# Splitting the edge-pass z operand into high and low float32r parts for the mix product of the last pass

A Trainium2 kernel in raw Bass, reviewed for correctness before it was run.

## The reference

~~~python
import numpy as np
import jax
import jax.numpy as jnp
def _softmax(x, axis=-1):
    return jax.nn.softmax(x, axis=axis)
def _gelu(x):
    return jax.nn.gelu(x, approximate=True)
def _silu(x):
    return jax.nn.silu(x)
def _sigmoid(x):
    return jax.nn.sigmoid(x)
def _layernorm(x, axis=-1, eps=1e-05):
    m = jnp.mean(x, axis=axis, keepdims=True)
    v = jnp.var(x, axis=axis, keepdims=True)
    return (x - m) / jnp.sqrt(v + eps)
def _scatter_add(tgt, idx, src, axis=0):
    return tgt.at[idx].add(src)
def _segment_sum(src, seg, n):
    return jax.ops.segment_sum(src, seg, n)
kernel_name = 'mk_gnn_resnorm_d2_gnn_r64_eb349b'
def setup_inputs(seed: int=0):
    np.random.seed(seed)
    _w = jnp.asarray
    def _rec_inputs():
        import jax
        import jax.numpy as jnp
        _gk = jax.random.key(seed)
        x = -0.0003713 + 1 * jax.random.normal(jax.random.fold_in(_gk, 1), (50000, 256), jnp.float32)
        src = jax.random.randint(jax.random.fold_in(_gk, 2), (12500,), 0, 50000, jnp.int32)
        dst = jnp.minimum((50000 * jax.random.uniform(jax.random.fold_in(_gk, 3), (12500,)) ** 2.0).astype(jnp.int32), 49999)
        _o = jnp.argsort(dst, stable=True)
        src = src[_o]
        dst = dst[_o]
        edge_attr_64 = -8.4373e-05 + 1.00001 * jax.random.normal(jax.random.fold_in(_gk, 12), (12500, 64), jnp.float32)
        edge_weight = jax.random.uniform(jax.random.fold_in(_gk, 14), (12500,), jnp.float32, 0.0, 0.999998)
        node_type_100 = jax.random.randint(jax.random.fold_in(_gk, 15), (50000,), 0, 100, jnp.int32)
        return (x, src, dst, edge_attr_64, edge_weight, node_type_100)
    x, src, dst, edge_attr_64, edge_weight, node_type_100 = _rec_inputs()
    def _L0_gnn_setup():
        import jax, jax.numpy as jnp
        import numpy as np
        N = 50000
        M = 12500
        H = 8
        DK = 32
        DV = 32
        DE = 256
        INV_SQRT_DK = float(1.0 / np.sqrt(DK))
        key = jax.random.key(seed)
        k0, k1, k2, k3 = jax.random.split(key, 4)
        x = jax.random.normal(k0, (N, DE), dtype=jnp.float32)
        edge_index = jax.random.randint(k1, (2, M), 0, N, dtype=jnp.int64)
        qkv_out = (2 * DK + DV) * H
        W_qkv = jax.random.normal(k2, (qkv_out, DE), dtype=jnp.float32) / np.sqrt(DE).astype(np.float32)
        b_qkv = jnp.zeros((qkv_out,), dtype=jnp.float32)
        W_ff = jax.random.normal(k3, (DE, DV * H), dtype=jnp.float32) / np.sqrt(DV * H).astype(np.float32)
        b_ff = jnp.zeros((DE,), dtype=jnp.float32)
        return {'x': x, 'edge_index': edge_index, 'W_qkv': W_qkv, 'b_qkv': b_qkv, 'W_ff': W_ff, 'b_ff': b_ff}
    _L0_gnn_all = _L0_gnn_setup()
    _L0_gnn_in = {k: v for k, v in _L0_gnn_all.items() if k in ('W_qkv', 'b_qkv', 'W_ff', 'b_ff')}
    del _L0_gnn_all
    def _L1_gnn_setup():
        import jax, jax.numpy as jnp
        import numpy as np
        N = 50000
        E = 12500
        C = 256
        RBF = 64
        NUM_SPECIES = 100
        CUTOFF = 5.0
        key = jax.random.key(seed)
        ks = jax.random.split(key, 10)
        node_z = jax.random.randint(ks[0], (N,), 0, NUM_SPECIES)
        node_feats = jax.random.normal(ks[1], (N, C), dtype=jnp.float32)
        senders = jax.random.randint(ks[2], (E,), 0, N)
        receivers = jnp.sort(jax.random.randint(ks[3], (E,), 0, N))
        edge_weight = jax.random.uniform(ks[4], (E,), dtype=jnp.float32)
        edge_feats = jax.random.normal(ks[5], (E, RBF), dtype=jnp.float32)
        embed_table = jax.random.normal(ks[6], (NUM_SPECIES, C), dtype=jnp.float32)
        lim_dp = float(np.sqrt(6.0 / (RBF + C)))
        W_dist = jax.random.uniform(ks[7], (RBF, C), minval=-lim_dp, maxval=lim_dp, dtype=jnp.float32)
        b_dist = jnp.zeros((C,), dtype=jnp.float32)
        lim_cb = float(np.sqrt(6.0 / (2 * C + C)))
        W_comb = jax.random.uniform(ks[8], (2 * C, C), minval=-lim_cb, maxval=lim_cb, dtype=jnp.float32)
        b_comb = jnp.zeros((C,), dtype=jnp.float32)
        return {'node_z': node_z, 'node_feats': node_feats, 'senders': senders, 'receivers': receivers, 'edge_weight': edge_weight, 'edge_feats': edge_feats, 'embed_table': embed_table, 'W_dist': W_dist, 'b_dist': b_dist, 'W_comb': W_comb, 'b_comb': b_comb}
    _L1_gnn_all = _L1_gnn_setup()
    _L1_gnn_in = {k: v for k, v in _L1_gnn_all.items() if k in ('embed_table', 'W_dist', 'b_dist', 'W_comb', 'b_comb')}
    del _L1_gnn_all
    return {'x': x, 'src': src, 'dst': dst, 'edge_attr_64': edge_attr_64, 'edge_weight': edge_weight, 'node_type_100': node_type_100, 'L0_gnn_W_qkv': _L0_gnn_in['W_qkv'], 'L0_gnn_b_qkv': _L0_gnn_in['b_qkv'], 'L0_gnn_W_ff': _L0_gnn_in['W_ff'], 'L0_gnn_b_ff': _L0_gnn_in['b_ff'], 'L1_gnn_embed_table': _L1_gnn_in['embed_table'], 'L1_gnn_W_dist': _L1_gnn_in['W_dist'], 'L1_gnn_b_dist': _L1_gnn_in['b_dist'], 'L1_gnn_W_comb': _L1_gnn_in['W_comb'], 'L1_gnn_b_comb': _L1_gnn_in['b_comb']}
def reference(x, src, dst, edge_attr_64, edge_weight, node_type_100, L0_gnn_W_qkv, L0_gnn_b_qkv, L0_gnn_W_ff, L0_gnn_b_ff, L1_gnn_embed_table, L1_gnn_W_dist, L1_gnn_b_dist, L1_gnn_W_comb, L1_gnn_b_comb):
    import jax
    import jax.numpy as jnp
    def _L0_gnn_ref(x, edge_index, W_qkv, b_qkv, W_ff, b_ff):
        import jax, jax.numpy as jnp
        import numpy as np
        N = 50000
        M = 12500
        H = 8
        DK = 32
        DV = 32
        DE = 256
        INV_SQRT_DK = float(1.0 / np.sqrt(DK))
        senders, receivers = (edge_index[0], edge_index[1])
        qkv = x @ W_qkv.T + b_qkv
        Q = qkv[:, :DK * H].reshape(N, H, DK)
        K = qkv[:, DK * H:2 * DK * H].reshape(N, H, DK)
        V = qkv[:, 2 * DK * H:].reshape(N, H, DV)
        att = jnp.einsum('mhd,mhd->mh', Q[receivers], K[senders]) * INV_SQRT_DK
        seg_max = jax.ops.segment_max(att, receivers, num_segments=N)
        e = jnp.exp(att - jax.lax.stop_gradient(seg_max)[receivers])
        denom = jax.ops.segment_sum(e, receivers, num_segments=N)[receivers]
        attention = jnp.where(denom > 0, e / denom, jnp.zeros_like(e))
        out = jax.ops.segment_sum(attention[:, :, None] * V[senders], receivers, num_segments=N)
        return out.reshape(N, H * DV) @ W_ff.T + b_ff
    def _L1_gnn_ref(node_z, node_feats, senders, receivers, edge_weight, edge_feats, embed_table, W_dist, b_dist, W_comb, b_comb):
        import jax, jax.numpy as jnp
        import numpy as np
        N = 50000
        E = 12500
        C = 256
        RBF = 64
        NUM_SPECIES = 100
        CUTOFF = 5.0
        cut = 0.5 * (jnp.cos(edge_weight * jnp.pi / CUTOFF) + 1.0)
        cut = cut * (edge_weight < CUTOFF).astype(jnp.float32)
        W = (edge_feats @ W_dist + b_dist) * cut[:, None]
        x_j = embed_table[node_z][senders]
        msgs = x_j * W
        agg = jax.ops.segment_sum(msgs, receivers, num_segments=node_feats.shape[0])
        out = jnp.concatenate([node_feats, agg], axis=1) @ W_comb + b_comb
        return out
    edge_index = jnp.stack([src, dst])
    x = _layernorm(x + _L0_gnn_ref(x, edge_index, L0_gnn_W_qkv, L0_gnn_b_qkv, L0_gnn_W_ff, L0_gnn_b_ff), axis=-1)
    x = _layernorm(x + _L1_gnn_ref(node_type_100, x, src, dst, edge_weight, edge_attr_64, L1_gnn_embed_table, L1_gnn_W_dist, L1_gnn_b_dist, L1_gnn_W_comb, L1_gnn_b_comb), axis=-1)
    return x
_drawn_inputs = setup_inputs
def setup_inputs(seed=0):
    import zlib
    import numpy as np
    out = dict(_drawn_inputs(seed))
    spreads = {'L0_gnn_b_qkv': (0.0, 0.296),
     'L0_gnn_b_ff': (0.0, 0.1),
     'L1_gnn_b_dist': (0.0, 0.324),
     'L1_gnn_b_comb': (0.0, 0.1)}
    factors = {'edge_weight': 8.0}
    for name, (base, spread) in spreads.items():
        noise = np.random.default_rng([zlib.crc32(name.encode()), seed]).standard_normal(out[name].shape)
        drawn = base * np.exp(spread * noise) if base else spread * noise
        out[name] = jnp.asarray(drawn.astype(out[name].dtype))
    for name, factor in factors.items():
        out[name] = (out[name] * factor).astype(out[name].dtype)
    return out
~~~

## The kernel before

This version passed the check below.

Parts that the change does not touch are left out, as marked.

~~~python
from contextlib import ExitStack
import concourse.bass as bass
from concourse import mybir
import numpy as np
P = 128
ALU = mybir.AluOpType
ACT = mybir.ActivationFunctionType
AX = mybir.AxisListType
F32 = mybir.dt.float32
BF16 = mybir.dt.bfloat16
I32 = mybir.dt.int32
F32R = mybir.dt.float32r
EPS = 1e-5
FAR = 1.0e30
SKIP = float(1 << 20)
CUTOFF = 5.0
def after(eng, sem, count):
    if count > 0:
        eng.wait_ge(sem, count)
def build(nc, x, src, dst, attr, weight, ntype, w_qkv, b_qkv, w_ff, b_ff, table, w_dist, b_dist, w_comb, b_comb, out):
    N, D = x.shape
    E, RBF = attr.shape
    SPECIES = table.shape[0]
    DC = D // P
    HD = 32
    HPC = P // HD
    SCALE = float(1.0 / np.sqrt(HD))
    ROWS = 4
    STEP = P * ROWS
    SLOTS = 4
    G = -(-N // STEP)
    REST = N - (G - 1) * STEP
    REST_J = 3
    REST_P = REST // REST_J
    assert REST_P * REST_J == REST and REST_P % 16 == 0 and REST_P <= P and G % 2 == 0
    EB = 2 * P
    B = -(-E // EB)
    T = 2 * B
    FULL_T, REST_E = divmod(E, P)
    TL = 7
    NCH = T // TL
    CH = TL * P
    H8 = D // HD
    RC = NCH * H8
    assert NCH * TL == T and RC <= P
    CHUNKS = 10
    CHUNK = E // CHUNKS
    assert CHUNK * CHUNKS == E
    assert T == FULL_T + 1 and B % 2 == 1 and T <= P
    LEAD = 9
    AFTER = LEAD + B
    ctx = ExitStack()
    def sb(name, shape, dt=F32):
        return ctx.enter_context(nc.sbuf_tensor(name, shape, dt))
    def sem(name):
        return ctx.enter_context(nc.semaphore(name))
    def sems(name):
        return [sem(f"{name}{i}") for i in range(2)]
    ps = ctx.enter_context(nc.psum_tensor("ps", [P, 8, 512], F32))
    def bank(k):
        return ps[:, k, :].rearrange("p (c n) -> p c n", c=2)
    ident = sb("ident", [P, P])
# ... lines 63 to 78 left out
    w_raw = raw.enter_context(nc.sbuf_tensor("w_raw", [P, 3 * DC + DC, D], F32))
# ... lines 80 to 105 left out
    zT = whole.enter_context(nc.sbuf_tensor("zT", [P, 2, DC, ROWS * P], F32))
    whole.close()
    z_hi = sb("z_hi", [P, 2, DC, ROWS * P], F32R)
    mix_hi, mix_lo = (sb(n, [P, DC, D], F32R) for n in ("mix_hi", "mix_lo"))
    stat = sb("stat", [P, SLOTS, ROWS, 6])
    mv = sb("mv", [P, SLOTS, ROWS, 2])
# ... lines 112 to 131 left out
    def so(name, shape, dt=F32):
        return sorting.enter_context(nc.sbuf_tensor(name, shape, dt))
# ... lines 134 to 146 left out
    def sx(name, shape, dt=F32):
        return softmax.enter_context(nc.sbuf_tensor(name, shape, dt))
    same_c, next_c, first_c, last_c, neg_a, neg_b = (sx(n, [RC, CH]) for n in ("same_c", "next_c", "first_c", "last_c", "neg_a", "neg_b"))
    run_c, seg_c, ex_c, a_c = (sx(n, [RC, CH]) for n in ("run_c", "seg_c", "ex_c", "a_c"))
    softmax.close()
    last_pass = ExitStack()
    def lp(name, shape, dt=F32):
        return last_pass.enter_context(nc.sbuf_tensor(name, shape, dt))
    atc = lp("atc", [P, 2, RBF + 1])
    atT = lp("atT", [RBF + 1, EB])
    hot = lp("hot", [P, EB], F32R)
    emb, msg = (lp(n, [P, 2, EB]) for n in ("emb", "msg"))
    ev, num, zeT = (lp(n, [P, 2, 2, EB]) for n in ("ev", "num", "zeT"))
    agg = lp("agg", [P, 3, 2, EB])
    est = lp("est", [P, 2, 6])
    emv = lp("emv", [P, 2, 2])
    esd1, er1, ess, esd2, er2 = (lp(n, [P, 2]) for n in ("esd1", "er1", "ess", "esd2", "er2"))
    t2 = lp("t2", [P, 2, D])
    ye, oe = (lp(n, [P, 2, 2, D]) for n in ("ye", "oe"))
    ejunk = lp("ejunk", [P, 2, D])
    last_pass.close()
    xs, xd = (sb(n, [P, 2, 2, D]) for n in ("xs", "xd"))
    xs_hi, xs_lo, xd_hi, xd_lo = (sb(n, [P, 2, EB], F32R) for n in ("xs_hi", "xs_lo", "xd_hi", "xd_lo"))
    xdT, vT = (sb(n, [P, 2, 2, EB]) for n in ("xdT", "vT"))
    qr, kr = (sb(n, [P, 2, EB]) for n in ("qr", "kr"))
    prod = sb("prod", [P, 2 * D])
    rest = sb("rest", [P, 13 * D])
    s_w = sem("weights_landed")
    s_rows = sem("edge_rows_landed")
    s_pad = sem("pads_set")
    s_const = sem("constants_set")
    s_lane = sem("lane_ready")
    s_id = sem("ident_ready")
    s_wchain = sem("weight_arithmetic")
    s_cm = sem("column_mean_ready")
    s_wready = sem("mix_weights_ready")
    s_wtp = sem("weight_transposed")
    s_wtc = sem("weight_copied")
    s_ef = sem("edge_rows_float")
    s_ep = sem("edge_columns_transposed")
    s_ec = sem("edge_columns_copied")
    s_sin = sem("cosine_ready")
    s_echain = sem("edge_arithmetic")
    s_idx = sem("edge_indices_ready")
    s_hs = sem("constants_cleared")
# ... lines 192 to 267 left out
    STEPS = ("flag0", "flag1", "flags", "running_maximum", "chunk_maximum", "flag_rows", "link0", "link1", "link2", "links", "far_links",
# ... lines 269 to 275 left out
    c_out = sem("attention_stored")
    l_ev = sems("values_and_attention_landed")
    l_x = sems("receiver_columns_landed")
    l_s = sems("same_receiver_landed")
    e_tb = sems("types_landed")
    e_at = sems("attributes_landed")
    e_sc = sems("scatter_landed")
    e_ev = sem("weighted_values_ready")
    e_num = sem("attention_sums_ready")
    e_atc = sem("attributes_scaled")
    e_atp = sem("attributes_transposed")
    e_atT = sem("attributes_copied")
    e_hot = sem("onehot_ready")
    e_embp = sem("embedding_product")
    e_emb = sem("embedding_copied")
    e_wdp = sem("filter_product")
    e_msg = sem("messages_ready")
    e_agg = sem("aggregate_ready")
    e_ffp = sem("ff_product")
    e_z = sem("edge_z_ready")
    e_zp = sem("edge_z_transposed")
    e_st = sem("edge_stats")
    e_mv = sem("edge_moments")
    e_s1 = sem("edge_std1")
    e_r1 = sem("edge_rstd1")
    e_mixp = sem("mix_product")
    e_aggp = sem("aggregate_product")
    e_t2 = sem("aggregate_term_copied")
    e_y = sem("edge_y_ready")
    e_ss = sem("edge_squares_summed")
    e_s2 = sem("edge_std2")
    e_r2 = sem("edge_rstd2")
    e_oe = sem("edge_output_ready")
    src_o = nc.dram_tensor("src_o", [E], I32).ap()
    dst_o = nc.dram_tensor("dst_o", [E], I32).ap()
    weight_o = nc.dram_tensor("weight_o", [E], F32).ap()
    attr_o = nc.dram_tensor("attr_o", [E, RBF], F32).ap()
    type_rows = nc.dram_tensor("type_rows", [T * P], F32).ap()
    xd_o = nc.dram_tensor("xd_o", [B, P, 2 * EB], F32).ap()
    v_o = nc.dram_tensor("v_o", [B, P, 2 * EB], F32).ap()
    a_o = nc.dram_tensor("a_o", [H8, T * P], F32).ap()
    same_o = nc.dram_tensor("same_o", [T * P], F32).ap()
    block = ctx.enter_context(nc.Block())
# ... lines 319 to 336 left out
    def lows(g):
        return DC * min(max(g - LEAD, 0), B)
    def flat(a):
        return a.rearrange("p c n -> p (c n)")
    def own(eng, passed):
        eng.sem_inc(passed, 1)
    A, AB, C = 5, slice(5, 7), 7
    @block.sync
    def _(sp):
# ... lines 346 to 393 left out
        def attributes():
            with sp.If(sp.value_load(unsorted[0:1, 0:1], min_val=0, max_val=E) < 2):
                sp.dma_start(attr_o, attr).then_inc(o_attr, 16)
        def row(a, lo, hi):
            return a[lo:hi].rearrange("(a n) -> a n", a=1)
        def chunk_load(t):
# ... lines 400 to 407 left out
        def keep_values(b):
            par = b % 2
            sp.wait_ge(e_v, 2 * (b + 1))
            sp.dma_start(v_o[b], flat(vT[:, par])).then_inc(e_vo[par], 16)
        def keep_receivers(b):
            par = b % 2
            sp.wait_ge(e_xdc, b + 1)
            sp.dma_start(xd_o[b], flat(xdT[:, par])).then_inc(e_xdo[par], 16)
        def same_store(t):
            sp.wait_ge(c_mask, 1)
# ... lines 418 to 431 left out
        def value_load(n):
            par = n % 2
            after(sp, e_ev, n - 1)
            sp.dma_start(flat(v2[:, par]), v_o[n]).then_inc(l_ev[par], 16)
        def attention_load(n):
            par = n % 2
# ... lines 438 to 445 left out
        def receiver_load(n):
            par = n % 2
            after(sp, e_z, 2 * (n - 1))
            sp.dma_start(flat(xd2[:, par]), xd_o[n]).then_inc(l_x[par], 16)
        sp.wait_ge(o_done, 1)
        sp.wait_ge(o_copied, 16 * 3)
# ... lines 452 to 514 left out
    def _(pool):
# ... lines 516 to 528 left out
        def move(t, e0):
# ... lines 530 to 537 left out
            for to, a in ((src_o.rearrange("(n a) -> n a", a=1), m_src), (dst_o.rearrange("(n a) -> n a", a=1), m_dst),
                          (weight_o.rearrange("(n a) -> n a", a=1), m_wgt), (attr_o, m_attr)):
                pool.indirect_dma_start(to, bass.IndirectOffsetOnAxis(m_rank[:], 0), a[:], None,
                                        bounds_check=E - 1, oob_is_err=False).then_inc(q_out, 16)
            pool.wait_ge(q_out, 64 * (t + 1))
        pool.wait_ge(o_flag, 1)
# ... lines 544 to 568 left out
            after(pool, n_st, g - 1)
            z = zin[0:np_, g % 2, 0:nj * D].rearrange("p (j d) -> p j d", j=nj)
            xx = xin[0:np_, q, 0:nj * D].rearrange("p (j d) -> p j d", j=nj)
            bb = bff_row[0:np_, :].rearrange("p (a d) -> p a d", a=1).to_broadcast([np_, nj, D])
            pool.tensor_tensor(z, xx, bb, ALU.add).then_inc(n_z, 1)
        def type_gather(t):
            pool.indirect_dma_start(ty[:, t, :], None, ntype_rows, bass.IndirectOffsetOnAxis(src_i[:, t:t + 1], 0)).then_inc(n_ty, 16)
        def gathers(n):
            par = n % 2
            after(pool, e_xdp, n - 1)
            for t in range(2):
                pool.indirect_dma_start(xd[:, par, t, :], None, x, bass.IndirectOffsetOnAxis(idx[:, n, 2 + t:3 + t], 0)).then_inc(e_g[par], 16)
            after(pool, e_xsp, n - 1)
            for t in range(2):
                pool.indirect_dma_start(xs[:, par, t, :], None, x, bass.IndirectOffsetOnAxis(idx[:, n, t:t + 1], 0)).then_inc(e_g[par], 16)
        def weigh(n):
            par = n % 2
            pool.wait_ge(l_ev[par], 80 * (n // 2 + 1))
            after(pool, e_num, 2 * (n - 1))
            after(pool, e_z, 2 * (n - 1))
            pool.tensor_tensor(ev[:, par], abc[:, par], v2[:, par], ALU.mult).then_inc(e_ev, 1)
        def scatter(n):
            par = n % 2
            pool.wait_ge(e_oe, 2 * (n + 1))
            for t in range(2):
                pool.indirect_dma_start(out, bass.IndirectOffsetOnAxis(idx[:, n, 4 + t:5 + t], 0), oe[:, par, t, :], None,
                                        bounds_check=N - 1, oob_is_err=False).then_inc(e_sc[par], 16)
        pool.iota(lane_i[:], [[0, 1]], base=0, channel_multiplier=1).then_inc(s_lane, 1)
        pool.wait_ge(s_w1, 16 * 4)
        for g in range(3):
            z_add(g)
        for g in range(G):
            if g == LEAD - 3:
                pool.wait_ge(s_idx, 1)
                gathers(0)
            if g == LEAD - 2:
                gathers(1)
            if inside(g + 3):
                z_add(g + 3)
            b = g - LEAD
            if within(b) and within(b + 2):
                gathers(b + 2)
            if within(b):
# ... lines 612 to 623 left out
                pool.wait_ge(c_mask, 3)
                pool.wait_ge(c_step, step["running_maximum"])
                pool.tensor_scalar(neg_a[:], first_c[:], FAR, -FAR, ALU.mult, ALU.add).then_inc(c_neg, 1)
            if g == AFTER + 6:
                pool.wait_ge(c_mask, 4)
                pool.wait_ge(c_step, step["chunk_maximum"])
                pool.tensor_scalar(neg_b[:], last_c[:], FAR, -FAR, ALU.mult, ALU.add).then_inc(c_neg, 1)
            if g == AFTER + 33:
                pool.wait_ge(n_ty, 16 * T)
                pool.tensor_copy(tyf[:], ty[:, :, 0]).then_inc(n_tf, 1)
        pool.wait_ge(c_step, step["attention"])
        pool.wait_ge(c_out, 16)
        pool.wait_ge(c_same, 16 * NCH)
        for i in range(-1, B + 4):
            if i == 4:
                for q in range(SLOTS):
                    pool.wait_ge(n_out[q], 16 * len(range(q, G, SLOTS)))
            if within(i - 4):
                scatter(i - 4)
            if within(i + 1):
                weigh(i + 1)
        for par in range(2):
            pool.wait_ge(e_sc[par], 32 * len(range(par, B, 2)))
    @block.tensor
    def _(pe):
        mm = pe.matmul
        pe.wait_ge(s_id, 1)
        pe.wait_ge(s_wchain, 7)
        for k in range(DC):
            last = mm(ps[:, 3, 0:D], ones_mean[:], wc[:, k, :], start=k == 0, stop=k == DC - 1)
        last.then_inc(s_cm, 1)
        def x_transposes(g):
            q = g % SLOTS
            np_, nj = size(g)
            pe.wait_ge(n_x[q], 16 * (g // SLOTS + 1))
            for c in range(DC):
                after(pe, n_tc, 2 * (g - 1) + c + 1)
                if in_parts(g - 1):
                    pe.wait_ge(n_zl, lows(g - 1) + c + 1)
                for j in range(nj):
                    last = pe.transpose(ps[:, c, j * P:j * P + np_], xin[0:np_, q, j * D + c * P:j * D + (c + 1) * P], ident[0:np_, 0:np_])
                last.then_inc(n_tp, 1)
        def z_product(g, h):
# ... lines 667 to 669 left out
            if in_parts(g):
                pe.wait_ge(s_mix, 4)
                pe.wait_ge(n_zl, lows(g + 1))
                for j in range(2 * h, 2 * h + 2):
                    to = ps[:, half(g, j), (j % 2) * D:(j % 2 + 1) * D]
                    for k in range(DC):
                        hi, lo = (a[:, g % 2, k, j * P:(j + 1) * P] for a in (z_hi, z_lo))
                        mm(to, hi, mix_hi[:, k, :], start=k == 0, stop=False)
                        mm(to, hi, mix_lo[:, k, :], start=False, stop=False)
                        last = mm(to, lo, mix_hi[:, k, :], start=False, stop=k == DC - 1)
                last.then_inc(n_y, 1)
                return
            for j in range(2 * h, min(2 * h + 2, nj)):
                for k in range(DC):
                    last = mm(ps[0:np_, half(g, j), (j % 2) * D:(j % 2 + 1) * D],
                              zT[:, g % 2, k, j * P:j * P + np_], w_mix[:, k, :], start=k == 0, stop=k == DC - 1)
            last.then_inc(n_y, 1)
        def edge_columns():
# ... lines 688 to 697 left out
        def columns(n):
# ... lines 699 to 701 left out
            for c in range(DC):
                for t in range(2):
                    last = pe.transpose(bank(A)[:, c, t * P:(t + 1) * P], xd[:, par, t, c * P:(c + 1) * P], ident[:])
            last.then_inc(e_xdp, 1)
            after(pe, e_v, 2 * n)
            for c in range(DC):
                for t in range(2):
                    last = pe.transpose(bank(A + 1)[:, c, t * P:(t + 1) * P], xs[:, par, t, c * P:(c + 1) * P], ident[:])
            last.then_inc(e_xsp, 1)
        def edge_product(to, hi, lo, o):
            for t in range(2):
                e = t * P
                mm(to[:, t, :], ones_r[:], b_rows[:, o // D, :], start=True, stop=False)
                for k in range(DC):
                    mm(to[:, t, :], hi[:, k, e:e + P], w_hi[:, k, o:o + D], start=False, stop=False)
                    mm(to[:, t, :], hi[:, k, e:e + P], w_lo[:, k, o:o + D], start=False, stop=False)
                    last = mm(to[:, t, :], lo[:, k, e:e + P], w_hi[:, k, o:o + D], start=False, stop=k == DC - 1)
            return last
        def q_product(b):
            pe.wait_ge(e_xdh, b + 1)
            pe.wait_ge(e_xdl, b + 1)
            after(pe, e_q, b)
            edge_product(bank(C), xd_hi, xd_lo, 0).then_inc(e_qp, 1)
        def k_product(b):
            pe.wait_ge(e_xsh, b + 1)
            pe.wait_ge(e_xsl, b + 1)
            pe.wait_ge(e_xdc, b + 1)
            edge_product(bank(A), xs_hi, xs_lo, D).then_inc(e_kp, 1)
        def v_product(b):
            to = bank(A + 1)
            for c in range(2):
                o = 2 * D + c * P
                for k in range(DC):
                    mm(to[:, c, :], w_hi[:, k, o:o + P], xs_hi[:, k, :], start=k == 0, stop=False)
                    mm(to[:, c, :], w_hi[:, k, o:o + P], xs_lo[:, k, :], start=False, stop=False)
                    last = mm(to[:, c, :], w_lo[:, k, o:o + P], xs_hi[:, k, :], start=False, stop=k == DC - 1)
            last.then_inc(e_vp, 1)
        def score_chunks():
# ... lines 740 to 745 left out
        def chunk_ends(n):
# ... lines 747 to 752 left out
            for k, col in enumerate(of):
                last = mm(ps[0:1, C, k * P:k * P + RC], col, ident[0:RC, 0:RC], start=True, stop=True)
            last.then_inc(c_edge, 1)
        def carry_columns(n):
            pe.wait_ge(c_step, step["sum_carries" if n else "maximum_carries"])
            for k in range(2):
                last = mm(ps[0:RC, C, 3 * P + k:3 * P + k + 1], cr[0:1, k, :], one_col[0:1, :], start=True, stop=True)
            last.then_inc(c_colp, 1)
        def type_transposes():
# ... lines 762 to 764 left out
        FF, ZP, MIX, AGG, AT, EMB, WD = (0, 1), 2, 3, 4, 5, 6, 7
        def ff(n):
            par = n % 2
            pe.wait_ge(e_num, 2 * (n + 1))
            after(pe, e_z, 2 * (n - 1))
            for c in range(2):
                for k in range(DC):
                    last = mm(bank(FF[par])[:, c, :], wff[:, k, c * P:(c + 1) * P], num[:, par, k, :], start=k == 0, stop=k == DC - 1)
            last.then_inc(e_ffp, 1)
        def z_rows(n):
            par = n % 2
            pe.wait_ge(e_z, 2 * (n + 1))
            after(pe, e_st, n)
            for t in range(2):
                for c in range(DC):
                    last = pe.transpose(bank(ZP)[:, t, c * P:(c + 1) * P], zeT[:, par, c, t * P:(t + 1) * P], ident[:])
            last.then_inc(e_zp, 1)
        def rows_product(to, cols_of, weights, bias):
            for t in range(2):
                if bias:
                    mm(to[:, t, :], ones_r[:], b_rows[:, 2, :], start=True, stop=False)
                for k in range(DC):
                    last = mm(to[:, t, :], cols_of[:, k, t * P:(t + 1) * P], weights[:, k, :], start=k == 0 and not bias, stop=k == DC - 1)
            return last
        def mix(n):
            after(pe, e_y, 2 * n)
            rows_product(bank(MIX), zeT[:, n % 2], w_mix, False).then_inc(e_mixp, 1)
        def aggregate(n):
            pe.wait_ge(e_agg, 2 * (n + 1))
            after(pe, e_t2, n)
            rows_product(bank(AGG), agg[:, n % 3], wc[:, DC:2 * DC, :], True).then_inc(e_aggp, 1)
        def attribute_columns(n):
            pe.wait_ge(e_atc, 3 * (n + 1))
            after(pe, e_atT, n)
            for t in range(2):
                last = pe.transpose(ps[0:RBF + 1, AT, t * P:(t + 1) * P], atc[:, t, :], ident[:])
            last.then_inc(e_atp, 1)
        def embedding(n):
            pe.wait_ge(e_hot, n + 1)
            after(pe, e_emb, n)
            for c in range(2):
                for k in range(2):
                    last = mm(bank(EMB)[:, c, :], tab2[:, k, c * P:(c + 1) * P], hot[0:SPECIES, :], start=k == 0, stop=k == 1)
            last.then_inc(e_embp, 1)
        def filters(n):
            pe.wait_ge(e_atT, n + 1)
            after(pe, e_msg, n)
            for c in range(2):
                last = mm(bank(WD)[:, c, :], wd[:, c * P:(c + 1) * P], atT[:], start=True, stop=True)
            last.then_inc(e_wdp, 1)
        pe.wait_ge(n_x[0], 16)
        x_transposes(0)
        pe.wait_ge(o_desc, 1)
        pe.wait_ge(s_hs, 5)
        mm(ps[0:1, 4, 0:1], descents[:], one_col[0:T, :], start=True, stop=True).then_inc(o_sum, 1)
        pe.wait_ge(s_wready, 2)
        pe.wait_ge(o_flag, 1)
# ... lines 822 to 878 left out
    def _(act):
# ... lines 880 to 904 left out
        def final(g):
# ... lines 906 to 909 left out
            for j in range(split(g)):
                last = act.activation(on[0:np_, q, j * D:(j + 1) * D], yn[0:np_, q, j * D:(j + 1) * D], ACT.Copy,
                                      scale=r2[0:np_, q, j:j + 1])
            last.then_inc(n_oa, 1)
        def weight_copies(k):
            act.wait_ge(s_wtp, 8 * k + 4)
            act.activation(w_hi[:, k, 0:2 * D], ps[:, A, :], ACT.Copy).then_inc(s_wtc, 1)
            act.wait_ge(s_wtp, 8 * k + 8)
            act.activation(w_hi[:, k, 2 * D:3 * D], ps[:, A + 1, 0:D], ACT.Copy).then_inc(s_wtc, 1)
            act.activation(wff[:, k, :], ps[:, A + 1, D:2 * D], ACT.Copy).then_inc(s_wtc, 1)
        def parts(n):
            par = n % 2
            act.wait_ge(e_xdp, n + 1)
            after(act, e_qp, n)
            act.activation(flat(xd_hi), ps[:, A, :], ACT.Copy).then_inc(e_xdh, 1)
            after(act, e_xdo[par], 16 * (n // 2))
            act.activation(flat(xdT[:, par]), ps[:, A, :], ACT.Copy).then_inc(e_xdc, 1)
            act.wait_ge(e_xsp, n + 1)
            after(act, e_vp, n)
            act.activation(flat(xs_hi), ps[:, A + 1, :], ACT.Copy).then_inc(e_xsh, 1)
        def q_copy(b):
            act.wait_ge(e_qp, b + 1)
            after(act, e_prod, b)
            act.activation(flat(qr), ps[:, C, :], ACT.Copy).then_inc(e_q, 1)
        def v_copy(b):
            par = b % 2
            act.wait_ge(e_vp, b + 1)
            after(act, e_vo[par], 16 * (b // 2))
            for c in range(2):
                act.activation(vT[:, par, c, :], bank(A + 1)[:, c, :], ACT.Identity, bias=bqkv[:, 4 + c:5 + c]).then_inc(e_v, 1)
        def scaled(n):
            par = n % 2
            act.wait_ge(e_at[par], 16 * (n // 2 + (2 if n == B - 1 else 1)))
            after(act, e_atp, n)
            for t in range(2):
                act.activation(atc[:, t, 0:RBF], at[:, par, t, :], ACT.Copy, scale=cut[:, n, t:t + 1]).then_inc(e_atc, 1)
            act.activation(atc[:, :, RBF], cut[:, n, 0:2], ACT.Copy).then_inc(e_atc, 1)
        def attribute_copy(n):
            act.wait_ge(e_atp, n + 1)
            after(act, e_wdp, n)
            act.activation(atT[:], ps[0:RBF + 1, 5, 0:EB], ACT.Copy).then_inc(e_atT, 1)
        def embedding_copy(n):
            act.wait_ge(e_embp, n + 1)
            after(act, e_msg, n)
            act.activation(flat(emb), ps[:, 6, :], ACT.Copy).then_inc(e_emb, 1)
        def edge_std1(n):
            act.wait_ge(e_mv, 2 * (n + 1))
            after(act, e_r1, n)
            act.activation(esd1[:], emv[:, :, 1], ACT.Sqrt, bias=eps_col[:]).then_inc(e_s1, 1)
        def agg_term(n):
            act.wait_ge(e_aggp, n + 1)
            after(act, e_y, 2 * n)
            act.activation(flat(t2), ps[:, 4, :], ACT.Copy).then_inc(e_t2, 1)
        def edge_squares(n):
            par = n % 2
            act.wait_ge(e_y, 2 * (n + 1))
            after(act, e_s2, n)
            for t in range(2):
                last = act.activation(ejunk[:, t, :], ye[:, par, t, :], ACT.Square, scale=float(D ** -0.5), accum_out=ess[:, t:t + 1])
            last.then_inc(e_ss, 1)
            act.wait_ge(e_ss, n + 1)
            after(act, e_r2, n)
            act.activation(esd2[:], ess[:], ACT.Sqrt, bias=eps_col[:]).then_inc(e_s2, 1)
        def edge_final(n):
            par = n % 2
            act.wait_ge(e_r2, n + 1)
            after(act, e_sc[par], 32 * (n // 2))
            for t in range(2):
                act.activation(oe[:, par, t, :], ye[:, par, t, :], ACT.Copy, scale=er2[:, t:t + 1]).then_inc(e_oe, 1)
        act.wait_ge(s_w1, 16 * 4)
        zT_copy(0)
        std1(0)
        for g in range(G):
# ... lines 983 to 998 left out
            if g == 3:
                act.wait_ge(s_wready, 2)
                for k in range(DC):
                    act.activation(mix_hi[:, k, :], w_mix[:, k, :], ACT.Copy).then_inc(s_mix, 1)
            if within(b):
                q_copy(b)
                v_copy(b)
            if g == AFTER + 13:
                act.wait_ge(c_step, step["difference"])
                act.activation(ex_c[:], run_c[:], ACT.Exp, scale=SCALE).then_inc(c_ex, 1)
            if g == AFTER + 33:
                act.wait_ge(s_tyt, 1)
                act.activation(ty_rows[:], ps[0:T, A, 0:P], ACT.Copy).then_inc(s_tyc, 1)
        squares(G - 1)
        final(G - 2)
        final(G - 1)
        act.wait_ge(c_out, 16)
        act.wait_ge(c_same, 16 * NCH)
        scaled(0)
        for i in range(-1, B + 3):
            if within(i + 1):
                attribute_copy(i + 1)
            if within(i + 2):
                scaled(i + 2)
            if within(i - 3):
                edge_final(i - 3)
            if within(i - 2):
                edge_std1(i - 2)
                agg_term(i - 2)
            if within(i + 1):
                embedding_copy(i + 1)
            if within(i - 2):
                edge_squares(i - 2)
    @block.vector
    def _(dve):
        dve.memset(half_pi[:], float(np.pi) / 2).then_inc(s_hs, 1)
        dve.memset(eps_col[:], EPS).then_inc(s_hs, 1)
        dve.memset(one_col[:], 1.0).then_inc(s_hs, 1)
        dve.memset(b_rows[:].bitcast(F32), 0.0).then_inc(s_hs, 1)
        dve.memset(lr[:], 0.0).then_inc(s_hs, 1)
        dve.wait_ge(s_hs, 5)
        dve.wait_ge(s_w1, 16 * 4)
        dve.wait_ge(s_id, 1)
        for c in range(DC):
            dve.tensor_tensor(wc[:, c, c * P:(c + 1) * P], wc[:, c, c * P:(c + 1) * P], ident[:], ALU.add).then_inc(s_wchain, 1)
        dve.wait_ge(s_wchain, 2)
        dve.tensor_reduce(wc_mean[:], wc[:], AX.X, ALU.add).then_inc(s_wsum, 1)
        dve.tensor_reduce(bc_mean[:], bc[:], AX.X, ALU.add).then_inc(s_wsum, 1)
# ... lines 1047 to 1050 left out
        for c in range(2 * DC):
            dve.tensor_scalar(wc[:, c, :], wc[:, c, :], wc_mean[:, c:c + 1], None, ALU.subtract).then_inc(s_wchain, 1)
        dve.tensor_scalar(bc[:], bc[:], bc_mean[:], None, ALU.subtract).then_inc(s_wchain, 1)
        dve.wait_ge(s_wchain, 7)
        dve.wait_ge(o_rows, 16 * 4)
# ... lines 1056 to 1059 left out
        for c in range(DC):
            dve.tensor_tensor(w_mix[:, c, :], wc[:, c, :], ps[:, 3, 0:D], ALU.subtract).then_inc(s_wready, 1)
        dve.wait_ge(o_sum, 1)
        dve.tensor_copy(unsorted[:], ps[0:1, 4, 0:1]).then_inc(o_flag, 1)
# ... lines 1064 to 1185 left out
        def receiver_low(n):
            dve.wait_ge(e_xdc, n + 1)
            dve.wait_ge(e_xdh, n + 1)
            after(dve, e_qp, n)
            dve.tensor_tensor(xd_lo[:], xdT[:, n % 2], xd_hi[:], ALU.subtract).then_inc(e_xdl, 1)
        def source_low(n):
            dve.wait_ge(e_xsh, n + 1)
            after(dve, e_vp, n)
            dve.tensor_tensor(xs_lo[:], bank(A + 1), xs_hi[:], ALU.subtract).then_inc(e_xsl, 1)
        def z_low(g):
            for c in range(DC):
                dve.wait_ge(n_tc, 2 * g + c + 1)
                after(dve, n_y, 2 * (g - 1))
                dve.scalar_tensor_tensor(out=z_lo[:, g % 2, c, :], in0=ps[:, c, :], scalar=bff_col[:, c:c + 1], in1=z_hi[:, g % 2, c, :],
                                         op0=ALU.add, op1=ALU.subtract).then_inc(n_zl, 1)
        by_chunk = att[:].rearrange("p (g r h) -> p r g h", g=TL, h=H8)
        def scores(b):
            dve.wait_ge(e_kp, b + 1)
            dve.wait_ge(e_q, b + 1)
            dve.tensor_tensor(prod[:], ps[:, A, :], flat(qr), ALU.mult).then_inc(e_prod, 1)
            dve.wait_ge(e_prod, b + 1)
            heads = prod[:].rearrange("p (t h f) -> p t h f", t=2, f=HD)
# ... lines 1208 to 1213 left out
        def weight_low(k):
            dve.wait_ge(s_wtc, 3 * (k + 1))
            dve.tensor_tensor(w_lo[:, k, 0:2 * D], ps[:, A, :], w_hi[:, k, 0:2 * D], ALU.subtract).then_inc(s_wlo, 1)
            dve.tensor_tensor(w_lo[:, k, 2 * D:3 * D], ps[:, A + 1, 0:D], w_hi[:, k, 2 * D:3 * D], ALU.subtract).then_inc(s_wlo, 1)
        def bias_parts():
            dve.wait_ge(s_w, 16 * 7)
# ... lines 1220 to 1223 left out
            dve.wait_ge(s_blow, 2)
            dve.tensor_tensor(b_rows[HD:HD + 1], b_raw[HD:HD + 1], b_hi[HD:HD + 1], ALU.subtract).then_inc(s_brow, 1)
        def table_parts():
            dve.wait_ge(s_w, 16 * 7)
            dve.tensor_copy(tab2[:, 0, :], tab[:]).then_inc(s_tab, 1)
            dve.wait_ge(s_tab, 1)
            dve.tensor_tensor(tab2[:, 1, :], tab[:], tab2[:, 0, :], ALU.subtract).then_inc(s_tab, 1)
        scores_c = ps[0:RC, AB, :].rearrange("p a n -> p (a n)")[:, 0:CH]
        def in_rows(n, k):
# ... lines 1233 to 1249 left out
        def softmax_step(k):
# ... lines 1251 to 1295 left out
            elif k == 12:
                dve.wait_ge(c_step, step["maximum"])
                dve.tensor_tensor(run_c[:], scores_c, a_c[:], ALU.subtract).then_inc(c_step, 1)
            elif k == 14:
                dve.wait_ge(c_ex, 1)
# ... lines 1301 to 1313 left out
            elif 21 <= k < 25:
                lo, hi = (k - 21) * (CH // 4), (k - 20) * (CH // 4)
                dve.wait_ge(c_step, step["sum"])
                last = dve.reciprocal(run_c[:, lo:hi], a_c[:, lo:hi])
                if k == 24:
                    last.then_inc(c_step, 1)
            elif k == 25:
                dve.wait_ge(c_step, step["reciprocal"])
                dve.tensor_tensor(a_c[:], ex_c[:], run_c[:], ALU.mult).then_inc(c_step, 1)
        def sums(n):
            par = n % 2
            dve.wait_ge(l_s[par], 16 * (n // 2 + 1))
            dve.wait_ge(e_ev, n + 1)
            after(dve, e_num, 2 * n)
            after(dve, e_ffp, n - 1)
            for c in range(2):
                dve.tensor_tensor_scan(out=num[:, par, c, :], data0=sbc[:, par, :], data1=ev[:, par, c, :],
                                       initial=num[:, 1 - par, c, EB - 1:EB] if n else 0.0, op0=ALU.mult, op1=ALU.add).then_inc(e_num, 1)
        def edge_z(n):
            par = n % 2
            dve.wait_ge(e_ffp, n + 1)
            dve.wait_ge(l_x[par], 16 * (n // 2 + 1))
            after(dve, e_zp, n - 1)
            after(dve, e_mixp, n - 1)
            for c in range(2):
                dve.scalar_tensor_tensor(out=zeT[:, par, c, :], in0=bank(par)[:, c, :], scalar=bff_col[:, c:c + 1], in1=xd2[:, par, c, :],
                                         op0=ALU.add, op1=ALU.add).then_inc(e_z, 1)
        def messages(n):
            par = n % 2
            now, past = n % 3, (n - 1) % 3
            dve.wait_ge(e_wdp, n + 1)
            dve.wait_ge(e_emb, n + 1)
            after(dve, e_agg, 2 * n)
            dve.tensor_tensor(msg[:], bank(7), emb[:], ALU.mult).then_inc(e_msg, 1)
            dve.wait_ge(e_msg, n + 1)
            after(dve, e_aggp, n - 2)
            for c in range(2):
                dve.tensor_tensor_scan(out=agg[:, now, c, :], data0=sbc[:, par, :], data1=msg[:, c, :],
                                       initial=agg[:, past, c, EB - 1:EB] if n else 0.0, op0=ALU.mult, op1=ALU.add).then_inc(e_agg, 1)
        def onehot(n):
            par = n % 2
            dve.wait_ge(e_tb[par], 16 * (n // 2 + 1))
            after(dve, e_embp, n)
            dve.tensor_scalar(hot[0:SPECIES, :], tybc[0:SPECIES, par, :], lane[0:SPECIES, 0:1], None, ALU.is_equal).then_inc(e_hot, 1)
        def edge_stats(n):
            dve.wait_ge(e_zp, n + 1)
            after(dve, e_mv, 2 * n)
            for t in range(2):
                last = dve.bn_stats(est[:, t, :], bank(2)[:, t, :])
            last.then_inc(e_st, 1)
            dve.wait_ge(e_st, n + 1)
# ... lines 1365 to 1367 left out
        def edge_y(n):
# ... lines 1369 to 1372 left out
            dve.wait_ge(e_r1, n + 1)
            dve.wait_ge(e_mixp, n + 1)
            dve.wait_ge(e_t2, n + 1)
            after(dve, e_oe, 2 * (n - 1))
            for t in range(2):
                dve.scalar_tensor_tensor(out=ye[:, par, t, :], in0=bank(3)[:, t, :], scalar=er1[:, t:t + 1], in1=t2[:, t, :],
                                         op0=ALU.mult, op1=ALU.add).then_inc(e_y, 1)
        def edge_rstd2(n):
# ... lines 1381 to 1387 left out
        for g in range(G):
# ... lines 1389 to 1420 left out
            if g == 4:
                dve.wait_ge(s_mix, 2)
                for k in range(DC):
                    dve.tensor_tensor(mix_lo[:, k, :], w_mix[:, k, :], mix_hi[:, k, :], ALU.subtract).then_inc(s_mix, 1)
            if g == LEAD + 30:
                table_parts()
# ... lines 1427 to 1446 left out
_INS = ["x", "src", "dst", "edge_attr_64", "edge_weight", "node_type_100", "L0_gnn_W_qkv", "L0_gnn_b_qkv", "L0_gnn_W_ff",
        "L0_gnn_b_ff", "L1_gnn_embed_table", "L1_gnn_W_dist", "L1_gnn_b_dist", "L1_gnn_W_comb", "L1_gnn_b_comb"]
def kernel(**inputs):
# ... lines 1450 to 1455 left out
    for name in _INS:
        a = _np.ascontiguousarray(inputs[name])
        arrays[f"in_{name}_dram"] = a
        args.append(nc.dram_tensor(f"in_{name}_dram", a.shape, _mybir.dt.from_np(a.dtype), kind="ExternalInput").ap())
    out = nc.dram_tensor("out_dram", inputs["x"].shape, _mybir.dt.float32, kind="ExternalOutput").ap()
# ... lines 1461 to 1464 left out
~~~

## The change

In the last pass, `mix` multiplied fp32 `zeT` by `w_mix`. The new version uses the three-term split already used in `z_product`: high × `mix_hi`, high × `mix_lo` and low × `mix_hi`, all in float32r. ScalarE makes the high part (`edge_z_high`) and GpSimd the low part (`edge_z_low`), each with its own semaphore. The two part buffers reuse `xd_hi` and `xd_lo`, which the earlier edge pass has finished with, so no SBUF is added.

~~~diff
--- before.py
+++ after.py
@@ -166,8 +166,9 @@
     ejunk = lp("ejunk", [P, 2, D])
     last_pass.close()
     xs, xd = (sb(n, [P, 2, 2, D]) for n in ("xs", "xd"))
     xs_hi, xs_lo, xd_hi, xd_lo = (sb(n, [P, 2, EB], F32R) for n in ("xs_hi", "xs_lo", "xd_hi", "xd_lo"))
+    ze_hi, ze_lo = xd_hi, xd_lo
     xdT, vT = (sb(n, [P, 2, 2, EB]) for n in ("xdT", "vT"))
     qr, kr = (sb(n, [P, 2, EB]) for n in ("qr", "kr"))
     prod = sb("prod", [P, 2 * D])
     rest = sb("rest", [P, 13 * D])
@@ -293,8 +294,10 @@
     e_agg = sem("aggregate_ready")
     e_ffp = sem("ff_product")
     e_z = sem("edge_z_ready")
     e_zp = sem("edge_z_transposed")
+    e_zh = sem("edge_z_high_parts")
+    e_zl = sem("edge_z_low_parts")
     e_st = sem("edge_stats")
     e_mv = sem("edge_moments")
     e_s1 = sem("edge_std1")
     e_r1 = sem("edge_rstd1")
@@ -586,8 +589,13 @@
             pool.wait_ge(l_ev[par], 80 * (n // 2 + 1))
             after(pool, e_num, 2 * (n - 1))
             after(pool, e_z, 2 * (n - 1))
             pool.tensor_tensor(ev[:, par], abc[:, par], v2[:, par], ALU.mult).then_inc(e_ev, 1)
+        def edge_z_low(n):
+            pool.wait_ge(e_z, 2 * (n + 1))
+            pool.wait_ge(e_zh, n + 1)
+            after(pool, e_mixp, n)
+            pool.tensor_tensor(flat(ze_lo), flat(zeT[:, n % 2]), flat(ze_hi), ALU.subtract).then_inc(e_zl, 1)
         def scatter(n):
             par = n % 2
             pool.wait_ge(e_oe, 2 * (n + 1))
             for t in range(2):
@@ -641,8 +649,10 @@
             if within(i - 4):
                 scatter(i - 4)
             if within(i + 1):
                 weigh(i + 1)
+            if within(i - 1):
+                edge_z_low(i - 1)
         for par in range(2):
             pool.wait_ge(e_sc[par], 32 * len(range(par, B, 2)))
     @block.tensor
     def _(pe):
@@ -787,9 +797,17 @@
                     last = mm(to[:, t, :], cols_of[:, k, t * P:(t + 1) * P], weights[:, k, :], start=k == 0 and not bias, stop=k == DC - 1)
             return last
         def mix(n):
             after(pe, e_y, 2 * n)
-            rows_product(bank(MIX), zeT[:, n % 2], w_mix, False).then_inc(e_mixp, 1)
+            pe.wait_ge(e_zh, n + 1)
+            pe.wait_ge(e_zl, n + 1)
+            for t in range(2):
+                for k in range(DC):
+                    hi, lo = (a[:, k, t * P:(t + 1) * P] for a in (ze_hi, ze_lo))
+                    mm(bank(MIX)[:, t, :], hi, mix_hi[:, k, :], start=k == 0, stop=False)
+                    mm(bank(MIX)[:, t, :], hi, mix_lo[:, k, :], start=False, stop=False)
+                    last = mm(bank(MIX)[:, t, :], lo, mix_hi[:, k, :], start=False, stop=k == DC - 1)
+            last.then_inc(e_mixp, 1)
         def aggregate(n):
             pe.wait_ge(e_agg, 2 * (n + 1))
             after(pe, e_t2, n)
             rows_product(bank(AGG), agg[:, n % 3], wc[:, DC:2 * DC, :], True).then_inc(e_aggp, 1)
@@ -955,8 +973,12 @@
         def edge_std1(n):
             act.wait_ge(e_mv, 2 * (n + 1))
             after(act, e_r1, n)
             act.activation(esd1[:], emv[:, :, 1], ACT.Sqrt, bias=eps_col[:]).then_inc(e_s1, 1)
+        def edge_z_high(n):
+            act.wait_ge(e_z, 2 * (n + 1))
+            after(act, e_mixp, n)
+            act.activation(flat(ze_hi), flat(zeT[:, n % 2]), ACT.Copy).then_inc(e_zh, 1)
         def agg_term(n):
             act.wait_ge(e_aggp, n + 1)
             after(act, e_y, 2 * n)
             act.activation(flat(t2), ps[:, 4, :], ACT.Copy).then_inc(e_t2, 1)
@@ -1021,8 +1043,10 @@
             if within(i + 2):
                 scaled(i + 2)
             if within(i - 3):
                 edge_final(i - 3)
+            if within(i - 1):
+                edge_z_high(i - 1)
             if within(i - 2):
                 edge_std1(i - 2)
                 agg_term(i - 2)
             if within(i + 1):
@@ -1333,9 +1357,10 @@
             par = n % 2
             dve.wait_ge(e_ffp, n + 1)
             dve.wait_ge(l_x[par], 16 * (n // 2 + 1))
             after(dve, e_zp, n - 1)
-            after(dve, e_mixp, n - 1)
+            after(dve, e_zh, n - 1)
+            after(dve, e_zl, n - 1)
             for c in range(2):
                 dve.scalar_tensor_tensor(out=zeT[:, par, c, :], in0=bank(par)[:, c, :], scalar=bff_col[:, c:c + 1], in1=xd2[:, par, c, :],
                                          op0=ALU.add, op1=ALU.add).then_inc(e_z, 1)
         def messages(n):
~~~

## The check

The check is the build for the chip, then a run in the instruction-level simulator with its race detector on. The run must end, and the outputs must be finite and agree with the reference within bounds. The ways it can end:

A. it passes
B. a data race: two accesses to the same memory (SBUF, PSUM or DRAM) that nothing orders, a PSUM bank conflict among them
C. a semaphore race: a wait that different increments can meet, or an increment or clear that is not ordered with a wait and can change what the wait sees
D. deadlock or hang: instructions wait on each other for ever, whether the build finds the cycle, the simulator stops, or the run times out
E. NaN or inf turns up in an output or on the way
F. wrong values: finite, but they differ from the reference by more than the check allows
G. a read of memory that was never written or still holds another tile's data, or an access out of bounds
H. the build refuses the kernel: no space, an operand or instruction that the hardware rules do not allow, or a check of the builder such as low-precision accumulation
I. the chip stops the program with an error

## The review, before the run

**Memory behind the new names (least trusted).** `ze_hi, ze_lo = xd_hi, xd_lo` takes buffers allocated after `last_pass.close()`. Every last-pass tensor was allocated before that close, so its bytes are handed out again to `xs`, `xd`, `xs_hi` and so on. The overlay was safe because the two groups lived in different phases. The new names use both groups in one phase.

Byte offsets per partition from the common base, ignoring a few bytes of padding:
- Last pass: `atc` 0–520, `atT` to 1544, `hot` to 2568, `emb` to 4616, `msg` to 6664, `ev` to 10760, `num` 10760–14856, `zeT` 14856–18952, `agg` after that.
- Edge pass: `xs` 0–4096, `xd` to 8192, `xs_hi` to 10240, `xs_lo` to 12288, `xd_hi` 12288–14336, `xd_lo` 14336–16384.

So `ze_hi` lies wholly inside `num`: the end of `num[:, 0, 1]`, all of `num[:, 1, 0]` and the start of `num[:, 1, 1]`. `ze_lo` covers the tail of `num[:, 1, 1]`, including column `EB - 1` that seeds the next scan, then all of `zeT[:, 0, 0]` and the start of `zeT[:, 0, 1]`. Padding of some tens of bytes does not separate them.

**What orders those accesses.**
- `edge_z_low(n)` writes over `zeT[:, 0]`. It waits for `e_z`, `e_zh` and `after(pool, e_mixp, n)`. `z_rows(n)` on TensorE reads `zeT` after the same `e_z`. Pool never waits for `e_zp`, and PE's `z_rows` does not wait for `e_zl`. For even n this is an unordered read and write.
- `edge_z_low(1)` also writes `zeT[:, 0]`, which DVE's `edge_z(2)` fills. The new wait there, `after(dve, e_zl, n - 1)`, asks only for one low part, that of trip 0.
- `edge_z_high(n)` writes over `num`. `sums(n + 1)` writes the other half of `num` and `ff(n + 1)` reads it. Neither waits for `e_zh`, and ScalarE waits for neither `e_num` nor `e_ffp` of that trip.

The hidden loop order may settle a few pairs, but it is unlikely to settle them all. Where it does, the scan carry and sums are overwritten and the values are wrong. The waits were evidently designed for buffers disjoint from `num` and `zeT`.

**Reuse of the parts, if they were disjoint.** Both writers wait for `e_mixp` at n, so `mix(n - 1)` has finished. `mix(n)` waits for both parts at n + 1. `edge_z(n)` waits for `e_zp`, `e_zh` and `e_zl` at n - 1, which frees `zeT[n % 2]` from trip n - 2. Those waits are sound for separate memory.

**Counts.** `e_zh`, `e_zl` and `e_mixp` each rise once per trip, 49 in all. `within(i - 1)` under ranges ending at `B + 3` and `B + 4` reaches every trip. Safe.

**Deadlock.** `edge_z_high(i - 1)` now precedes `agg_term(i - 2)` and `embedding_copy(i + 1)` on ScalarE. A DVE order with `edge_y(i - 2)` or `messages(i + 1)` ahead of `edge_z(i - 1)` would close a cycle. That order is not shown; a modest risk.

**PSUM.** `bank(MIX)` is still guarded by `after(pe, e_y, 2 * n)`. The t = 0 group ends before t = 1 starts; by the Trainium skill's "PSUM — Partial Sum Buffer", a start flag clears bits and not data, so the shared bank is fine. Pool reads SBUF only.

**Shapes, dtypes, numerics.** The parts are `[P, 2, EB]`, matching `zeT[:, n % 2]` after `flat`. `mix_hi` and `mix_lo` are outside the overlays and finished in steps 3 and 4. The three-term product matches `z_product`. A float32r operand on GpSimd is not seen elsewhere in the shown code; a small build risk.

**Space.** Nothing is added. Allocating the pair with `lp` would end near 41.6 KB, under the 44.0 KB reserved through `rest`.

Chances: A 4, B 82, C 1, D 4, E 1, F 5, G 1, H 2, I 0.

Forecast: B.

## The result

The version failed with a data race.

~~~text
RaceCondition: Single-core race (core 0)
WRITE(xd_hi) without proper synchronization with prior op READ(num) which is PE instruction #4773, but this WRITE is only synchronized with PE instructions through #4764.
Prior Instruction I-10054 :  PE Matmult wait:S[attention_sums_ready]>=4 out=[dt.float32@ps_set+512:[[4096, 128], [1, 256]]] in=[dt.float32@num_set+512:[[1024, 128], [1, 256]], dt.float32@wff_set:[[512, 128], [1, 128]]] start_tensor_calc=True stop_tensor_calc=False tile_size=(128, 128) tile_position=(0, 0) 
Current Instruction I-15516 : ACT Activation wait:S[edge_z_ready]>=2 out=[dt.float32r@xd_hi_set:[[512, 128], [1, 512]]] in=[dt.float32@zeT_set:[[1024, 128], [1, 512]], 0, 1, 0] func=ActivationFunctionType.Copy  update:S[edge_z_high_parts]++1
~~~

## The repair

A later version passed the same check. Against the failing version:

~~~diff
--- before.py
+++ after.py
@@ -161,19 +161,19 @@
     est = lp("est", [P, 2, 6])
     emv = lp("emv", [P, 2, 2])
     esd1, er1, ess, esd2, er2 = (lp(n, [P, 2]) for n in ("esd1", "er1", "ess", "esd2", "er2"))
     t2 = lp("t2", [P, 2, D])
     ye, oe = (lp(n, [P, 2, 2, D]) for n in ("ye", "oe"))
     ejunk = lp("ejunk", [P, 2, D])
     last_pass.close()
     xs, xd = (sb(n, [P, 2, 2, D]) for n in ("xs", "xd"))
     xs_hi, xs_lo, xd_hi, xd_lo = (sb(n, [P, 2, EB], F32R) for n in ("xs_hi", "xs_lo", "xd_hi", "xd_lo"))
-    ze_hi, ze_lo = xd_hi, xd_lo
+    ze_hi, ze_lo = (z_lo[:, 0, c, :].rearrange("p (c n) -> p c n", c=2) for c in range(DC))
     xdT, vT = (sb(n, [P, 2, 2, EB]) for n in ("xdT", "vT"))
     qr, kr = (sb(n, [P, 2, EB]) for n in ("qr", "kr"))
     prod = sb("prod", [P, 2 * D])
     rest = sb("rest", [P, 13 * D])
     s_w = sem("weights_landed")
     s_rows = sem("edge_rows_landed")
     s_pad = sem("pads_set")
     s_const = sem("constants_set")
     s_lane = sem("lane_ready")
~~~

## Why

**The cause.** `ze_hi, ze_lo = xd_hi, xd_lo` reuses memory from the earlier edge pass. `xs`, `xd`, `xs_hi`, `xs_lo`, `xd_hi` and `xd_lo` are allocated after `last_pass.close()`, so they take the bytes that `atc`, `atT`, `hot` and the other last-pass tensors were given. The overlay relies on their living in different phases. The change writes one group while the other is in use.

**The overlap.** Count bytes per partition from the common base, without padding. `num` runs from 10760 to 14856, and `num[:, 1, 0]` from 12808 to 13832. `xd_hi` runs from 12288 to 14336, so it holds the whole of `num[:, 1, 0]`.

**The two instructions.**
- The write waits for `edge_z_ready>=2`. `act.wait_ge(e_z, 2 * (n + 1))` makes that n = 0, so it is `edge_z_high(0)`.
- The read waits for `attention_sums_ready>=4`. `pe.wait_ge(e_num, 2 * (n + 1))` makes that n = 1. Its input is `num_set+512`, which is `num[:, 1, 0]`, and its output `ps_set+512` is bank 1, which is `FF[1]`. With `wff_set` at offset 0 it is the first matmul of `ff(1)`.

**Why nothing orders them.** ScalarE reaches `edge_z_high(0)` through `e_z`. That comes from `edge_z(0)`, which waits for `e_ffp` at 1, the end of `ff(0)`. No wait asks for `ff(1)`. The new semaphores order the parts against `zeT` and `mix`, not against `num`.

**A wait for `ff(n + 1)` would not be enough (not run).** `sums(n)` starts from `num[:, 1 - par, c, EB - 1:EB]`. The last columns of `num[:, 0, 1]` and `num[:, 1, 0]` both lie inside `xd_hi`.
- If `edge_z_high(0)` comes before `sums(1)`, it destroys a carry that `sums(1)` needs.
- If it comes between `sums(1)` and `sums(2)`, it destroys one that `sums(2)` needs.
- If it comes between `sums(2)` and `sums(3)`, it destroys one that `sums(3)` needs.
- It cannot come after `sums(3)`. On Pool, `weigh(3)` follows `edge_z_low(0)`, which waits for `e_zh`.

The carry matters wherever the mask in the first column of `sbc` is not zero.

`xd_lo`, from 14336 to 16384, covers the tail of `num[:, 1, 1]` and most of `zeT[:, 0]`. The report stops before any such pair.

**The repair.** One line changes. `ze_hi, ze_lo = (z_lo[:, 0, c, :].rearrange("p (c n) -> p c n", c=2) for c in range(DC))` puts the parts in the two column blocks of `z_lo[:, 0]`. Each block has 512 columns and becomes `[P, 2, EB]`. `z_low` fills `z_lo` and `z_product` reads it before the last pass.

This removes the cause: `num` and `zeT` are no longer written over. It does more than silence the check, because the race pair no longer shares bytes. Every other line of the change stays: `e_zh`, `e_zl`, the waits in `edge_z`, the loop placement and the three-term `mix`. The passing run shows that none of them was at fault.

**Not settled.** The declaration of `z_lo` and the PE, DVE and ScalarE orders in part are left out. That `z_lo` lies apart from the last-pass tensors rests on the passing run. Which instruction is #4764 cannot be told, and neither can how far the failing version's values would have been off.

## On a chip

Yes, very probably, though not run on one: ScalarE can overwrite attention sums that TensorE or the next scan still needs, which gives wrong values with no error from the code. This rests on the allocations and waits in the code, and on the Trainium skill's "Trainium Architecture — The Big Picture", which says that engines run in parallel and that unsynchronised access to the same memory is a real hazard.

## The review in hindsight

The forecast was right and the review named the very pair. The deciding step was to lay out byte offsets on both sides of `last_pass.close()`, which gave "`ze_hi` lies wholly inside `num`". It then wrote that `edge_z_high(n)` writes over `num`, that `ff(n + 1)` reads it, and that ScalarE waits "for neither `e_num` nor `e_ffp` of that trip". With n = 0 that is the report.

Two small points remain. It listed the `zeT` pair with `z_rows` first, while the tool stopped at the `num` pair. It also said that `sums(n + 1)` writes "the other half of `num`" without separating even from odd trips: for even n all of `num[:, 1, 0]` and the start of `num[:, 1, 1]` are hit, for odd n only about the last 130 columns of `num[:, 0, 1]`.

Its finding that the new waits are "sound for separate memory" is borne out, since the repair changes only the memory. The deadlock and float32r-on-GpSimd risks did not show in the passing run, which keeps that loop order; GpSimd still writes the low part there.

## What to carry to other kernels

When a buffer is reused under a new name, find what else was allocated at its bytes, above all around an `ExitStack` that is closed early. A buffer that is dead in its own phase may lie under tensors that are live in the next one. Lay out offsets for both groups, and check each new writer against every tensor it covers, carries between trips included. Semaphores that are right for separate memory say nothing about an overlay.
